# Gather completion tracked per half pair with a bounded run-ahead, and the feature rows of the replicated multiplicand interleaved across partition groups

A Trainium2 kernel in raw Bass, reviewed for correctness before it was run.

## The reference

~~~python
import numpy as np
import jax
import jax.numpy as jnp
def _softmax(x, axis=-1):
    return jax.nn.softmax(x, axis=axis)
def _gelu(x):
    return jax.nn.gelu(x, approximate=True)
def _silu(x):
    return jax.nn.silu(x)
def _sigmoid(x):
    return jax.nn.sigmoid(x)
def _layernorm(x, axis=-1, eps=1e-05):
    m = jnp.mean(x, axis=axis, keepdims=True)
    v = jnp.var(x, axis=axis, keepdims=True)
    return (x - m) / jnp.sqrt(v + eps)
def _scatter_add(tgt, idx, src, axis=0):
    return tgt.at[idx].add(src)
def _segment_sum(src, seg, n):
    return jax.ops.segment_sum(src, seg, n)
kernel_name = 'mk_dlrm_tower_d1_rec_r8_ea4f64'
def setup_inputs(seed: int=0):
    np.random.seed(seed)
    _w = jnp.asarray
    def _rec_inputs():
        import jax
        import jax.numpy as jnp
        _tk = jax.random.key(seed)
        dense_ctx = jax.random.normal(jax.random.fold_in(_tk, 190), (1024, 16), jnp.float32)
        ids = jnp.stack([jax.random.randint(jax.random.fold_in(_tk, 200 + f), (1024,), 0, v, jnp.int32) for f, v in enumerate([1000, 12500, 125000, 12500, 125000, 1250, 1000, 1000, 1250, 125000, 1000, 12500, 125000, 125000, 1000, 1250, 125000, 12500, 125000, 12500, 1000, 12500, 125000, 125000, 125000, 1000, 125000, 1000, 1250, 1000, 125000, 12500])], axis=1)
        tbl_0 = 0.05 * jax.random.normal(jax.random.fold_in(_tk, 500 + 0), (1000, 16), jnp.float32)
        tbl_1 = 0.05 * jax.random.normal(jax.random.fold_in(_tk, 500 + 1), (12500, 16), jnp.float32)
        tbl_2 = 0.05 * jax.random.normal(jax.random.fold_in(_tk, 500 + 2), (125000, 16), jnp.float32)
        tbl_3 = 0.05 * jax.random.normal(jax.random.fold_in(_tk, 500 + 3), (12500, 16), jnp.float32)
        tbl_4 = 0.05 * jax.random.normal(jax.random.fold_in(_tk, 500 + 4), (125000, 16), jnp.float32)
        tbl_5 = 0.05 * jax.random.normal(jax.random.fold_in(_tk, 500 + 5), (1250, 16), jnp.float32)
        tbl_6 = 0.05 * jax.random.normal(jax.random.fold_in(_tk, 500 + 6), (1000, 16), jnp.float32)
        tbl_7 = 0.05 * jax.random.normal(jax.random.fold_in(_tk, 500 + 7), (1000, 16), jnp.float32)
        tbl_8 = 0.05 * jax.random.normal(jax.random.fold_in(_tk, 500 + 8), (1250, 16), jnp.float32)
        tbl_9 = 0.05 * jax.random.normal(jax.random.fold_in(_tk, 500 + 9), (125000, 16), jnp.float32)
        tbl_10 = 0.05 * jax.random.normal(jax.random.fold_in(_tk, 500 + 10), (1000, 16), jnp.float32)
        tbl_11 = 0.05 * jax.random.normal(jax.random.fold_in(_tk, 500 + 11), (12500, 16), jnp.float32)
        tbl_12 = 0.05 * jax.random.normal(jax.random.fold_in(_tk, 500 + 12), (125000, 16), jnp.float32)
        tbl_13 = 0.05 * jax.random.normal(jax.random.fold_in(_tk, 500 + 13), (125000, 16), jnp.float32)
        tbl_14 = 0.05 * jax.random.normal(jax.random.fold_in(_tk, 500 + 14), (1000, 16), jnp.float32)
        tbl_15 = 0.05 * jax.random.normal(jax.random.fold_in(_tk, 500 + 15), (1250, 16), jnp.float32)
        tbl_16 = 0.05 * jax.random.normal(jax.random.fold_in(_tk, 500 + 16), (125000, 16), jnp.float32)
        tbl_17 = 0.05 * jax.random.normal(jax.random.fold_in(_tk, 500 + 17), (12500, 16), jnp.float32)
        tbl_18 = 0.05 * jax.random.normal(jax.random.fold_in(_tk, 500 + 18), (125000, 16), jnp.float32)
        tbl_19 = 0.05 * jax.random.normal(jax.random.fold_in(_tk, 500 + 19), (12500, 16), jnp.float32)
        tbl_20 = 0.05 * jax.random.normal(jax.random.fold_in(_tk, 500 + 20), (1000, 16), jnp.float32)
        tbl_21 = 0.05 * jax.random.normal(jax.random.fold_in(_tk, 500 + 21), (12500, 16), jnp.float32)
        tbl_22 = 0.05 * jax.random.normal(jax.random.fold_in(_tk, 500 + 22), (125000, 16), jnp.float32)
        tbl_23 = 0.05 * jax.random.normal(jax.random.fold_in(_tk, 500 + 23), (125000, 16), jnp.float32)
        tbl_24 = 0.05 * jax.random.normal(jax.random.fold_in(_tk, 500 + 24), (125000, 16), jnp.float32)
        tbl_25 = 0.05 * jax.random.normal(jax.random.fold_in(_tk, 500 + 25), (1000, 16), jnp.float32)
        tbl_26 = 0.05 * jax.random.normal(jax.random.fold_in(_tk, 500 + 26), (125000, 16), jnp.float32)
        tbl_27 = 0.05 * jax.random.normal(jax.random.fold_in(_tk, 500 + 27), (1000, 16), jnp.float32)
        tbl_28 = 0.05 * jax.random.normal(jax.random.fold_in(_tk, 500 + 28), (1250, 16), jnp.float32)
        tbl_29 = 0.05 * jax.random.normal(jax.random.fold_in(_tk, 500 + 29), (1000, 16), jnp.float32)
        tbl_30 = 0.05 * jax.random.normal(jax.random.fold_in(_tk, 500 + 30), (125000, 16), jnp.float32)
        tbl_31 = 0.05 * jax.random.normal(jax.random.fold_in(_tk, 500 + 31), (12500, 16), jnp.float32)
        _rk = jax.random.fold_in(_tk, 7)
        W_top1 = 0.0693375 * jax.random.normal(jax.random.fold_in(_tk, 801), (208, 512), jnp.float32)
        W_top2 = 0.0441942 * jax.random.normal(jax.random.fold_in(_tk, 802), (512, 256), jnp.float32)
        W_top3 = 0.0625 * jax.random.normal(jax.random.fold_in(_tk, 803), (256, 1), jnp.float32)
        b_top1 = jnp.zeros((512,), jnp.float32)
        b_top2 = jnp.zeros((256,), jnp.float32)
        return (dense_ctx, ids, tbl_0, tbl_1, tbl_2, tbl_3, tbl_4, tbl_5, tbl_6, tbl_7, tbl_8, tbl_9, tbl_10, tbl_11, tbl_12, tbl_13, tbl_14, tbl_15, tbl_16, tbl_17, tbl_18, tbl_19, tbl_20, tbl_21, tbl_22, tbl_23, tbl_24, tbl_25, tbl_26, tbl_27, tbl_28, tbl_29, tbl_30, tbl_31, W_top1, b_top1, W_top2, b_top2, W_top3)
    dense_ctx, ids, tbl_0, tbl_1, tbl_2, tbl_3, tbl_4, tbl_5, tbl_6, tbl_7, tbl_8, tbl_9, tbl_10, tbl_11, tbl_12, tbl_13, tbl_14, tbl_15, tbl_16, tbl_17, tbl_18, tbl_19, tbl_20, tbl_21, tbl_22, tbl_23, tbl_24, tbl_25, tbl_26, tbl_27, tbl_28, tbl_29, tbl_30, tbl_31, W_top1, b_top1, W_top2, b_top2, W_top3 = _rec_inputs()
    def _L0_rec_setup():
        import jax, jax.numpy as jnp
        import numpy as np
        B, M, D = (2048, 32, 16)
        LAYERS = [64, 64, 64]
        key = jax.random.key(seed)
        ks = jax.random.split(key, 4)
        inp = {'embeddings': jax.random.normal(ks[0], (B, M, D), dtype=jnp.float32)}
        hk_1 = M
        for i, hk in enumerate(LAYERS):
            scale = (2.0 / (M * hk_1 + hk)) ** 0.5
            inp[f'W{i}'] = jax.random.normal(ks[i + 1], (M, hk_1, hk), dtype=jnp.float32) * scale
            hk_1 = hk
        return inp
    _L0_rec_all = _L0_rec_setup()
    _L0_rec_in = {k: v for k, v in _L0_rec_all.items() if k in ('W0', 'W1', 'W2')}
    del _L0_rec_all
    return {'dense_ctx': dense_ctx, 'ids': ids, 'tbl_0': tbl_0, 'tbl_1': tbl_1, 'tbl_2': tbl_2, 'tbl_3': tbl_3, 'tbl_4': tbl_4, 'tbl_5': tbl_5, 'tbl_6': tbl_6, 'tbl_7': tbl_7, 'tbl_8': tbl_8, 'tbl_9': tbl_9, 'tbl_10': tbl_10, 'tbl_11': tbl_11, 'tbl_12': tbl_12, 'tbl_13': tbl_13, 'tbl_14': tbl_14, 'tbl_15': tbl_15, 'tbl_16': tbl_16, 'tbl_17': tbl_17, 'tbl_18': tbl_18, 'tbl_19': tbl_19, 'tbl_20': tbl_20, 'tbl_21': tbl_21, 'tbl_22': tbl_22, 'tbl_23': tbl_23, 'tbl_24': tbl_24, 'tbl_25': tbl_25, 'tbl_26': tbl_26, 'tbl_27': tbl_27, 'tbl_28': tbl_28, 'tbl_29': tbl_29, 'tbl_30': tbl_30, 'tbl_31': tbl_31, 'W_top1': W_top1, 'b_top1': b_top1, 'W_top2': W_top2, 'b_top2': b_top2, 'W_top3': W_top3, 'L0_rec_W0': _L0_rec_in['W0'], 'L0_rec_W1': _L0_rec_in['W1'], 'L0_rec_W2': _L0_rec_in['W2']}
def reference(dense_ctx, ids, tbl_0, tbl_1, tbl_2, tbl_3, tbl_4, tbl_5, tbl_6, tbl_7, tbl_8, tbl_9, tbl_10, tbl_11, tbl_12, tbl_13, tbl_14, tbl_15, tbl_16, tbl_17, tbl_18, tbl_19, tbl_20, tbl_21, tbl_22, tbl_23, tbl_24, tbl_25, tbl_26, tbl_27, tbl_28, tbl_29, tbl_30, tbl_31, W_top1, b_top1, W_top2, b_top2, W_top3, L0_rec_W0, L0_rec_W1, L0_rec_W2):
    import jax
    import jax.numpy as jnp
    def _L0_rec_ref(embeddings, W0, W1, W2):
        import jax, jax.numpy as jnp
        import numpy as np
        B, M, D = (2048, 32, 16)
        LAYERS = [64, 64, 64]
        x0 = embeddings
        xk = x0
        outs = []
        for W in (W0, W1, W2):
            xk = jax.nn.relu(jnp.einsum('bmd,bhd,mhk->bkd', x0, xk, W))
            outs.append(jnp.sum(xk, axis=2))
        return jnp.concatenate(outs, axis=1)
    e = jnp.stack([tbl_0[ids[:, 0]], tbl_1[ids[:, 1]], tbl_2[ids[:, 2]], tbl_3[ids[:, 3]], tbl_4[ids[:, 4]], tbl_5[ids[:, 5]], tbl_6[ids[:, 6]], tbl_7[ids[:, 7]], tbl_8[ids[:, 8]], tbl_9[ids[:, 9]], tbl_10[ids[:, 10]], tbl_11[ids[:, 11]], tbl_12[ids[:, 12]], tbl_13[ids[:, 13]], tbl_14[ids[:, 14]], tbl_15[ids[:, 15]], tbl_16[ids[:, 16]], tbl_17[ids[:, 17]], tbl_18[ids[:, 18]], tbl_19[ids[:, 19]], tbl_20[ids[:, 20]], tbl_21[ids[:, 21]], tbl_22[ids[:, 22]], tbl_23[ids[:, 23]], tbl_24[ids[:, 24]], tbl_25[ids[:, 25]], tbl_26[ids[:, 26]], tbl_27[ids[:, 27]], tbl_28[ids[:, 28]], tbl_29[ids[:, 29]], tbl_30[ids[:, 30]], tbl_31[ids[:, 31]]], axis=1)
    z = _L0_rec_ref(e, L0_rec_W0, L0_rec_W1, L0_rec_W2)
    z = z.reshape(z.shape[0], -1)
    h = jnp.concatenate([z, dense_ctx], axis=1)
    h = jnp.maximum(h @ W_top1 + b_top1, 0.0)
    h = jnp.maximum(h @ W_top2 + b_top2, 0.0)
    y = h @ W_top3
    return y
_drawn_inputs = setup_inputs
def setup_inputs(seed=0):
    import zlib
    import numpy as np
    out = dict(_drawn_inputs(seed))
    spreads = {'b_top1': (0.0, 2.0), 'b_top2': (0.0, 0.8)}
    factors = {'tbl_0': 8.0,
     'tbl_1': 8.0,
     'tbl_2': 8.0,
     'tbl_3': 8.0,
     'tbl_4': 8.0,
     'tbl_5': 8.0,
     'tbl_6': 8.0,
     'tbl_7': 8.0,
     'tbl_8': 8.0,
     'tbl_9': 8.0,
     'tbl_10': 8.0,
     'tbl_11': 8.0,
     'tbl_12': 8.0,
     'tbl_13': 8.0,
     'tbl_14': 8.0,
     'tbl_15': 8.0,
     'tbl_16': 8.0,
     'tbl_17': 8.0,
     'tbl_18': 8.0,
     'tbl_19': 8.0,
     'tbl_20': 8.0,
     'tbl_21': 8.0,
     'tbl_22': 8.0,
     'tbl_23': 8.0,
     'tbl_24': 8.0,
     'tbl_25': 8.0,
     'tbl_26': 8.0,
     'tbl_27': 8.0,
     'tbl_28': 8.0,
     'tbl_29': 8.0,
     'tbl_30': 8.0,
     'tbl_31': 8.0,
     'L0_rec_W0': 3.639,
     'L0_rec_W1': 8.0,
     'L0_rec_W2': 8.0,
     'dense_ctx': 7.584}
    for name, (base, spread) in spreads.items():
        noise = np.random.default_rng([zlib.crc32(name.encode()), seed]).standard_normal(out[name].shape)
        drawn = base * np.exp(spread * noise) if base else spread * noise
        out[name] = jnp.asarray(drawn.astype(out[name].dtype))
    for name, factor in factors.items():
        out[name] = (out[name] * factor).astype(out[name].dtype)
    return out
~~~

## The kernel before

This version passed the check below.

~~~python
from contextlib import ExitStack
import concourse.bass as bass
from concourse import mybir
F32 = mybir.dt.float32
I32 = mybir.dt.int32
U32 = mybir.dt.uint32
ALU = mybir.AluOpType
RELU = mybir.ActivationFunctionType.Relu
SQUARE = mybir.ActivationFunctionType.Square
AX_X = mybir.AxisListType.X
B, M, D = 1024, 32, 16
K = 64
Q = 4
CHUNK = 512
PAIR = 2 * CHUNK
NP = B * D // PAIR
BP = PAIR // D
BC = CHUNK // D
GPP = BP // Q
T = M // Q
ST = 4
XT = 2
QB = 2
RING = 4
POOL_RING = 2
M_BUFS = 3
POOL_FROM = 3
F1, F2 = 512, 256
NCTX = 16
SLOTS = [(1, 0)]
for _p in range(1, NP):
    SLOTS += [(1, _p), (2, _p - 1)]
SLOTS += [(2, NP - 1)]
NS = len(SLOTS)
SLOT_OF = {s: i for i, s in enumerate(SLOTS)}
def v0_units(i):
    return 3 if i >= POOL_FROM else 4
UNIT_BASE = [0]
for _i in range(NS):
    UNIT_BASE.append(UNIT_BASE[-1] + v0_units(_i) + 4)
SUMS_AT = [(3, 5), (4, 6)] + [(0, 3)] * NS
POOL_SEQ = [("x", 2)]
for _i in range(POOL_FROM, NS):
    POOL_SEQ.append(("u", _i))
    if SLOTS[_i][0] == 1 and SLOTS[_i][1] + 1 < NP:
        POOL_SEQ.append(("x", SLOTS[_i][1] + 1))
POOL_AT = {s: i for i, s in enumerate(POOL_SEQ)}
def build(nc, ids, limits, tables, wa, wb, wd, sel, selt, w1, w2, wt1, bt1, wt2, bt2, wt3, dense, out):
    ctx = ExitStack()
    with ctx:
        def sb(name, shape, dt=F32):
            return ctx.enter_context(nc.sbuf_tensor(name, shape, dt))
        def pb(name, shape):
            return ctx.enter_context(nc.psum_tensor(name, shape, F32))
        def sem(name):
            return ctx.enter_context(nc.semaphore(name))
        x0_dram = nc.dram_tensor("x0_scratch", [NP, 2 * M, PAIR], F32).ap()
        ids_sb = sb("ids_sb", [128, NP * GPP], I32)
        lim_sb = sb("lim_sb", [128, 2])
        rows_sb = sb("rows_sb", [128, NP * GPP], U32)
        gath = [sb(f"gath{i}", [128, GPP, D]) for i in range(2)]
        x0c = [sb(f"x0c{i}", [2 * M, CHUNK]) for i in range(2)]
        x_rep = sb("x_rep", [128, PAIR])
        x_rot = sb("x_rot", [128, XT, PAIR])
        xsq = sb("xsq", [2 * M, CHUNK])
        sums_sq = sb("sums_sq", [128, QB, PAIR])
        m_rep = sb("m_rep", [128, M_BUFS * T, PAIR])
        wa_sb = sb("wa_sb", [128, ST, K])
        wb_sb = sb("wb_sb", [128, ST, K])
        w0_sb = sb("w0_sb", [128, ST, K])
        wd_sb = sb("wd_sb", [2 * M, K])
        wdiag_sb = sb("wdiag_sb", [2 * M, K])
        sel_sb = sb("sel_sb", [2 * M, QB, 128])
        selt_sb = sb("selt_sb", [128, QB, 2 * M])
        w_sb = [None, sb("w1_sb", [128, 2, T, K]), sb("w2_sb", [128, 2, T, K])]
        b1_sb = sb("b1_sb", [128, F1 // 128])
        b2_sb = sb("b2_sb", [128, F2 // 128])
        wt3_sb = sb("wt3_sb", [128, F2 // 128])
        state = [sb(f"state{l}", [128, CHUNK]) for l in range(3)]
        z_sb = [sb(f"z{l}_sb", [128, NP, BC]) for l in range(3)]
        xb = [sb(f"xb{i}", [128, PAIR]) for i in range(2)]
        prod = sb("prod", [128, RING, 2, PAIR])
        prod_pool = sb("prod_pool", [128, POOL_RING, 2, PAIR])
        spare = (NP - 3) % M_BUFS * T
        z01 = m_rep[:, spare, :]
        z2c = m_rep[0:K + NCTX, spare + 1, :]
        wt2_sb = m_rep[:, spare + 2, :].rearrange("p (c f) -> p c f", f=F2)
        wt1a = m_rep[:, spare + 3, 0:F1]
        wt1b = m_rep[0:K + NCTX, spare + 3, F1:2 * F1]
        h1 = prod[:, 0:2, :, :].rearrange("p a b c -> p (a b) c")
        h2 = prod[:, 2, :, :]
        y_sb = prod[0:1, 3, 0, :]
        rep = [pb(f"rep{v}", [128, PAIR]) for v in range(2)]
        acc1 = pb("acc1", [128, CHUNK])
        acc2 = pb("acc2", [128, CHUNK])
        pair_sum = pb("pair_sum", [128, PAIR])
        acc0 = pair_sum[:, 0:CHUNK]
        acc_of = [acc0, acc1, acc2]
        top = [rep[0][:, 0:CHUNK], rep[0][:, CHUNK:PAIR], rep[1][:, 0:CHUNK], rep[1][:, CHUNK:PAIR]]
        ids_in = sem("ids_in")
        w0_in = sem("w0_in")
        w1_in = sem("w1_in")
        w2_in = sem("w2_in")
        top_in = sem("top_in")
        rows_ready = sem("rows_ready")
        w0_summed = sem("w0_summed")
        w0_ready = sem("w0_ready")
        diag_summed = sem("diag_summed")
        diag_ready = sem("diag_ready")
        gathered = [sem(f"gathered{i}") for i in range(2)]
        x0_stored = sem("x0_stored")
        x0c_in = [sem(f"x0c_in{i}") for i in range(2)]
        x_in = sem("x_in")
        m_in = [[sem(f"m_in{i}_{j}") for j in range(T // 2)] for i in range(M_BUFS)]
        sums_ready = sem("sums_ready")
        sq_ready = sem("sq_ready")
        sq_used = sem("sq_used")
        xsq_ready = sem("xsq_ready")
        first_x = sem("first_x")
        first_rep = sem("first_rep")
        l0_done = sem("l0_done")
        rep0_ready = sem("rep0_ready")
        rep1_ready = sem("rep1_ready")
        xb_ready = sem("xb_ready")
        unit_ready = sem("unit_ready")
        unit_used = sem("unit_used")
        pool_ready = sem("pool_ready")
        pool_used = sem("pool_used")
        state_ready = [sem(f"state_ready{l}") for l in range(3)]
        z_ready = [sem(f"z_ready{l}") for l in range(3)]
        z_in = [sem(f"z_in{i}") for i in range(2)]
        top_ready = sem("top_ready")
        top_read = sem("top_read")
        y_ready = sem("y_ready")
        out_done = sem("out_done")
        def after(eng, s, count):
            if count > 0:
                eng.wait_ge(s, count)
        def m_tiles(p, t, n):
            first = p % M_BUFS * T + t
            return m_rep[:, first:first + n, :]
        def m_loaded(eng, p, j):
            eng.wait_ge(m_in[p % M_BUFS][j], 16 * Q * (p // M_BUFS + 1))
        def x_multiplied(eng, p):
            if p < 2:
                eng.wait_ge(first_x, p + 1)
            else:
                eng.wait_ge(pool_ready, POOL_AT[("x", p)] + 1)
        def slot_read(eng, i):
            eng.wait_ge(unit_ready, UNIT_BASE[i + 1])
            if i >= POOL_FROM:
                eng.wait_ge(pool_ready, POOL_AT[("u", i)] + 1)
        block = ctx.enter_context(nc.Block())
        @block.sync
        def _(sp):
            sp.dma_start(ids_sb[:, :], ids).then_inc(ids_in, 16)
            sp.dma_start(lim_sb[:, :], limits).then_inc(ids_in, 16)
            for p in range(NP):
                sp.wait_ge(gathered[p % 2], 16 * GPP * (p // 2 + 1))
                dst = x0_dram[p].rearrange("(again m) c -> again (m c)", again=2).rearrange("again (r c) -> r again c", c=PAIR // Q)
                src = gath[p % 2][:, :, :].rearrange("r g d -> r (g d)")
                sp.dma_start(dst, src[:, None, :].to_broadcast([128, 2, PAIR // Q])).then_inc(x0_stored, 16)
                sp.wait_ge(x0_stored, 16 * (p + 1))
                after(sp, l0_done, p - 1)
                for a in range(2):
                    sp.dma_start(x0c[p % 2][M * a:M * a + M, :],
                                 x0_dram[p, 0:M, CHUNK * a:CHUNK * a + CHUNK]).then_inc(x0c_in[p % 2], 16)
                if p > 0:
                    x_multiplied(sp, p - 1)
                rows = x0_dram[p, 0:1, :]
                src = bass.AP(rows.tensor, rows.offset, [[PAIR, M], [0, Q], [1, PAIR]])
                sp.dma_start(x_rep[:, :], src).then_inc(x_in, 16)
                for t in range(XT):
                    rows = x0_dram[p, 1 + Q * t:2 + Q * t, :]
                    src = bass.AP(rows.tensor, rows.offset, [[PAIR, M], [PAIR, Q], [1, PAIR]])
                    sp.dma_start(x_rot[:, t, :], src).then_inc(x_in, 16)
                if p >= M_BUFS:
                    slot_read(sp, SLOT_OF[(2, p - M_BUFS)])
                for j in range(T // 2):
                    for q in range(Q):
                        m = T * q + 2 * j
                        rows = x0_dram[p, m:m + 1, :]
                        src = bass.AP(rows.tensor, rows.offset, [[0, M], [1, 2 * PAIR]])
                        dst = m_tiles(p, 2 * j, 2)[M * q:M * q + M]
                        sp.dma_start(dst, src).then_inc(m_in[p % M_BUFS][j], 16)
            slot_read(sp, SLOT_OF[(2, NP - 3)])
            for src, dst in ((wt1[0:2 * K, :], wt1a), (wt1[2 * K:3 * K + NCTX, :], wt1b), (wt2, wt2_sb), (wt3, wt3_sb[:, :]),
                             (bt1, b1_sb[:, :]), (bt2, b2_sb[:, :]), (dense, z2c[K:K + NCTX, :])):
                sp.dma_start(dst, src).then_inc(top_in, 16)
            for half in range(2):
                ps = slice(NP // 2 * half, NP // 2 * half + NP // 2)
                for l, dst in ((0, z01[0:K, :]), (1, z01[K:2 * K, :]), (2, z2c[0:K, :])):
                    sp.wait_ge(z_ready[l], ps.stop)
                    v = dst.rearrange("k (p a b) -> k p a b", a=2, b=BC)
                    for a in range(2):
                        sp.dma_start(v[:, ps, a, :], z_sb[l][K * a:K * a + K, ps, :]).then_inc(z_in[half], 16)
            sp.wait_ge(y_ready, Q)
            sp.dma_start(out.rearrange("b one -> one b"), y_sb).then_inc(out_done, 16)
            sp.wait_ge(out_done, 16)
        @block.gpsimd
        def _(pool):
            def gather(first, count):
                for n in range(first, min(first + count, NP * GPP)):
                    p, g = n // GPP, n % GPP
                    if g == 0:
                        after(pool, x0_stored, 16 * (p - 1))
                    pool.indirect_dma_start(
                        out=gath[p % 2][:, g, :], out_offset=None, in_=tables,
                        in_offset=bass.IndirectOffsetOnAxis(ap=rows_sb[:, n:n + 1], axis=0),
                    ).then_inc(gathered[p % 2], 16)
            def product(at, in0, in1):
                if at < POOL_RING:
                    pool.wait_ge(l0_done, at + 1)
                else:
                    pool.wait_ge(pool_used, at - POOL_RING + 1)
                nc.gpsimd.tensor_tensor(prod_pool[:, at % POOL_RING], in0, in1[:, None, :].to_broadcast([128, 2, PAIR]),
                                        ALU.mult).then_inc(pool_ready, 1)
            def layer0_product(p):
                pool.wait_ge(x_in, 16 * (1 + XT) * (p + 1))
                product(POOL_AT[("x", p)], x_rot[:, :, :], x_rep)
            def unit(i):
                l, p = SLOTS[i]
                m_loaded(pool, p, T // 2 - 1)
                pool.wait_ge(xb_ready, i - POOL_FROM + 1)
                product(POOL_AT[("u", i)], m_tiles(p, T - 2, 2), xb[i % 2])
            pool.wait_ge(rows_ready, 1)
            gather(0, 56)
            layer0_product(2)
            gather(56, 16)
            ahead = 72
            for i in range(POOL_FROM, NS):
                l, p = SLOTS[i]
                if l == 1:
                    unit(i)
                    gather(ahead, 4)
                    if p + 1 < NP:
                        layer0_product(p + 1)
                    gather(ahead + 4, 2)
                    ahead += 6
                else:
                    gather(ahead, 5)
                    unit(i)
                    gather(ahead + 5, 5)
                    ahead += 10
        @block.vector
        def _(dve):
            dve.wait_ge(ids_in, 32)
            nc.vector.tensor_scalar(rows_sb[:, :], ids_sb[:, :], lim_sb[:, 0:1], lim_sb[:, 1:2],
                                    ALU.min, ALU.add).then_inc(rows_ready, 1)
            dve.wait_ge(w0_in, 5 * 16)
            nc.vector.tensor_tensor(w0_sb[:, 0:XT, :], wa_sb[:, 0:XT, :], wb_sb[:, 0:XT, :], ALU.add)
            nc.vector.tensor_tensor(wa_sb[:, XT:ST, :], wa_sb[:, XT:ST, :], wb_sb[:, XT:ST, :], ALU.add).then_inc(w0_summed, 1)
            dve.wait_ge(w0_summed, 1)
            nc.vector.tensor_scalar(w0_sb[:, XT:ST, :], wa_sb[:, XT:ST, :], 0.5, None, ALU.mult).then_inc(w0_ready, 1)
            dve.wait_ge(diag_summed, 1)
            nc.vector.tensor_tensor(wdiag_sb[:, :], wd_sb[:, :], acc1[0:2 * M, 0:K], ALU.subtract).then_inc(diag_ready, 1)
            def first_layer0(p):
                dve.wait_ge(x_in, 16 * (1 + XT) * (p + 1))
                nc.vector.tensor_tensor(prod_pool[:, p], x_rot[:, :, :], x_rep[:, None, :].to_broadcast([128, XT, PAIR]),
                                        ALU.mult).then_inc(first_x, 1)
            def unit(number, in0, in1):
                after(dve, unit_used, number - RING + 1)
                nc.vector.tensor_tensor(prod[:, number % RING], in0, in1[:, None, :].to_broadcast([128, 2, PAIR]),
                                        ALU.mult).then_inc(unit_ready, 1)
            def sum_d(l, p):
                dve.wait_ge(state_ready[l], p + 1)
                nc.vector.tensor_reduce(out=z_sb[l][:, p, :], in_=state[l][:, :].rearrange("k (b d) -> k b d", d=D),
                                        op=ALU.add, axis=AX_X).then_inc(z_ready[l], 1)
            first_layer0(0)
            dve.wait_ge(state_ready[0], 1)
            for v in range(2):
                for q in range(Q):
                    last = nc.vector.tensor_copy(rep[v][M * q:M * q + M, CHUNK:PAIR], state[0][K + M * v:K + M * v + M, :])
                last.then_inc(first_rep, 1)
            for i, (l, p) in enumerate(SLOTS):
                base, nv = UNIT_BASE[i], v0_units(i)
                if i >= POOL_FROM:
                    dve.wait_ge(xb_ready, i - POOL_FROM + 1)
                else:
                    dve.wait_ge(rep0_ready, i + 1)
                if i == 0:
                    dve.wait_ge(first_rep, 1)
                for u in range(nv):
                    m_loaded(dve, p, u)
                    unit(base + u, m_tiles(p, 2 * u, 2), rep[0])
                    if u == 1 and l == 1 and p < 2:
                        sum_d(0, p)
                    if u == 1 and l == 1 and p > 0:
                        sum_d(1, p - 1)
                dve.wait_ge(rep1_ready, i + 1)
                if i == 0:
                    dve.wait_ge(first_rep, 2)
                for u in range(T // 2):
                    m_loaded(dve, p, u)
                    unit(base + nv + u, m_tiles(p, 2 * u, 2), rep[1])
                    if i == 0 and u == 0:
                        first_layer0(1)
                    if u == 0 and l == 2 and p + 2 < NP:
                        sum_d(0, p + 2)
                    if u == 1 and l == 2 and p > 0:
                        sum_d(2, p - 1)
                    if u == 1 and i == NS - 1:
                        sum_d(1, NP - 1)
            sum_d(2, NP - 1)
            dve.wait_ge(top_ready, 2 * (F1 + F2) // 128 + 1)
            for j in range(2, Q):
                nc.vector.tensor_copy(y_sb[:, B // Q * j:B // Q * j + B // Q],
                                      top[0][M * j:M * j + 1, 0:B // Q]).then_inc(y_ready, 1)
        @block.scalar
        def _(act):
            for src, dst, signal in ((wa, wa_sb[:, :, :], w0_in), (wb, wb_sb[:, :, :], w0_in), (wd, wd_sb[:, :], w0_in),
                                     (selt, selt_sb[:, :, :], w0_in), (sel, sel_sb[:, :, :], w0_in),
                                     (w1, w_sb[1][:, :, :, :], w1_in), (w2, w_sb[2][:, :, :, :], w2_in)):
                act.dma_start(dst, src).then_inc(signal, 16)
            def relu_state(l, p):
                after(act, z_ready[l], p)
                if l < 2 and p > 0:
                    act.wait_ge(rep1_ready, SLOT_OF[(l + 1, p - 1)] + 1)
                nc.scalar.activation(state[l][:, :], acc_of[l][:, :], RELU).then_inc(state_ready[l], 1)
            def relu_slot(i):
                act.wait_ge(unit_used, UNIT_BASE[i + 1])
                if i >= POOL_FROM:
                    act.wait_ge(pool_used, POOL_AT[("u", i)] + 1)
                relu_state(*SLOTS[i])
            def relu0(p):
                act.wait_ge(l0_done, p + 1)
                relu_state(0, p)
            def square_x(p):
                act.wait_ge(x0c_in[p % 2], 32 * (p // 2 + 1))
                after(act, l0_done, p)
                nc.scalar.activation(xsq[:, :], x0c[p % 2][:, :], SQUARE).then_inc(xsq_ready, 1)
            def square(p, t):
                act.wait_ge(sums_ready, QB * p + t + 1)
                after(act, sq_used, p)
                nc.scalar.activation(sums_sq[:, t, :], pair_sum[:, :], SQUARE).then_inc(sq_ready, 1)
            def replicate(i, v, chunks=2):
                l, p = SLOTS[i]
                act.wait_ge(state_ready[l - 1], p + 1)
                for a in range(chunks):
                    for q in range(Q):
                        last = nc.scalar.copy(rep[v][M * q:M * q + M, CHUNK * a:CHUNK * a + CHUNK],
                                              state[l - 1][K * a + M * v:K * a + M * v + M, :])
                last.then_inc(rep1_ready if v else rep0_ready, 1)
            def copy_xb(i):
                if i < POOL_FROM:
                    return
                act.wait_ge(rep0_ready, i + 1)
                if i - 2 >= POOL_FROM:
                    act.wait_ge(pool_ready, POOL_AT[("u", i - 2)] + 1)
                nc.scalar.copy(xb[i % 2][:, :], rep[0][:, :]).then_inc(xb_ready, 1)
            square_x(0)
            square(0, 0)
            square(0, 1)
            relu0(0)
            replicate(0, 0, 1)
            replicate(0, 1, 1)
            for i, (l, p) in enumerate(SLOTS):
                nxt = p + 1 if l == 1 and p + 1 < NP else None
                if i > 0:
                    act.wait_ge(unit_ready, UNIT_BASE[i])
                    replicate(i, 1)
                if i == 0:
                    square_x(1)
                    square(1, 0)
                    square(1, 1)
                    relu0(1)
                elif i > 1 and nxt is not None:
                    square_x(nxt)
                    square(nxt, 0)
                if l == 2 and p + 2 < NP:
                    relu0(p + 2)
                at_once = 0 < i < NS - 1 and SLOTS[i + 1] == (2, SLOTS[i - 1][1])
                if at_once:
                    relu_slot(i - 1)
                if i + 1 < NS:
                    act.wait_ge(unit_ready, UNIT_BASE[i] + v0_units(i))
                    replicate(i + 1, 0)
                    copy_xb(i + 1)
                if i == 1:
                    square_x(nxt)
                    square(nxt, 0)
                    square(nxt, 1)
                elif i > 1 and nxt is not None:
                    square(nxt, 1)
                if i > 0 and not at_once:
                    relu_slot(i - 1)
            relu_slot(NS - 1)
            act.wait_ge(top_in, 7 * 16)
            g = 0
            for half in range(2):
                for mt in range(F1 // 128):
                    act.wait_ge(top_ready, g + 1)
                    nc.scalar.activation(h1[:, mt, CHUNK * half:CHUNK * half + CHUNK], top[g % 4], RELU,
                                         bias=b1_sb[:, mt:mt + 1]).then_inc(top_read, 1)
                    g += 1
            for half in range(2):
                for mt in range(F2 // 128):
                    act.wait_ge(top_ready, g + 1)
                    nc.scalar.activation(h2[:, mt, CHUNK * half:CHUNK * half + CHUNK], top[g % 4], RELU,
                                         bias=b2_sb[:, mt:mt + 1]).then_inc(top_read, 1)
                    g += 1
            act.wait_ge(top_ready, g + 1)
            for j in range(2):
                nc.scalar.copy(y_sb[:, B // Q * j:B // Q * j + B // Q],
                               top[0][M * j:M * j + 1, 0:B // Q]).then_inc(y_ready, 1)
        @block.tensor
        def _(pe):
            def pair_sums(p, t):
                n = QB * p + t
                pe.wait_ge(x0c_in[p % 2], 32 * (p // 2 + 1))
                if t == 0:
                    after(pe, state_ready[0], p)
                else:
                    pe.wait_ge(sq_ready, n)
                for a in range(2):
                    last = nc.tensor.matmul(pair_sum[:, CHUNK * a:CHUNK * a + CHUNK], sel_sb[M * a:M * a + M, t, :],
                                            x0c[p % 2][M * a:M * a + M, :], start=True, stop=True)
                last.then_inc(sums_ready, 1)
            def layer0(p):
                pe.wait_ge(sq_ready, QB * p + QB)
                for t in range(QB):
                    for a in range(2):
                        last = nc.tensor.matmul(acc0[K * a:K * a + K, :], w0_sb[:, XT + t, :],
                                                sums_sq[:, t, CHUNK * a:CHUNK * a + CHUNK], start=t == 0, stop=False)
                last.then_inc(sq_used, 1)
                x_multiplied(pe, p)
                at = p if p < 2 else POOL_AT[("x", p)] % POOL_RING
                for t in range(XT):
                    for a in range(2):
                        last = nc.tensor.matmul(acc0[K * a:K * a + K, :], w0_sb[:, t, :],
                                                prod_pool[:, at, t, CHUNK * a:CHUNK * a + CHUNK], start=False, stop=False)
                if p >= 2:
                    last.then_inc(pool_used, 1)
                pe.wait_ge(xsq_ready, p + 1)
                for a in range(2):
                    last = nc.tensor.matmul(acc0[K * a:K * a + K, :], wdiag_sb[M * a:M * a + M, :],
                                            xsq[M * a:M * a + M, :], start=False, stop=True)
                last.then_inc(l0_done, 1)
            def unit(acc, src, ws, start, stop, used):
                for k, w in enumerate(ws):
                    for a in range(2):
                        last = nc.tensor.matmul(acc[K * a:K * a + K, :], w, src[:, k, CHUNK * a:CHUNK * a + CHUNK],
                                                start=start and k == 0, stop=stop and k == 1)
                last.then_inc(used, 1)
            pe.wait_ge(w0_ready, 1)
            for t in range(QB):
                last = nc.tensor.matmul(acc1[0:2 * M, 0:K], selt_sb[:, t, :], w0_sb[:, XT + t, :], start=t == 0, stop=t == QB - 1)
            last.then_inc(diag_summed, 1)
            pair_sums(0, 0)
            pair_sums(0, 1)
            pe.wait_ge(diag_ready, 1)
            layer0(0)
            pe.wait_ge(w1_in, 16)
            pe.wait_ge(w2_in, 16)
            for i, (l, p) in enumerate(SLOTS):
                base, nv = UNIT_BASE[i], v0_units(i)
                acc, w = acc_of[l], w_sb[l]
                pooled = i >= POOL_FROM
                after(pe, state_ready[l], p)
                for n in range(nv + 4):
                    pe.wait_ge(unit_ready, base + n + 1)
                    v, u = (0, n) if n < nv else (1, n - nv)
                    unit(acc, prod[:, (base + n) % RING], [w[:, v, 2 * u + k, :] for k in range(2)],
                         n == 0, not pooled and n == nv + 3, unit_used)
                    if l == 1 and p + 1 < NP and n in SUMS_AT[i]:
                        pair_sums(p + 1, SUMS_AT[i].index(n))
                    if i == 0 and n == 6:
                        layer0(1)
                if pooled:
                    at = POOL_AT[("u", i)]
                    pe.wait_ge(pool_ready, at + 1)
                    unit(acc, prod_pool[:, at % POOL_RING], [w[:, 0, T - 2 + k, :] for k in range(2)], False, True, pool_used)
                if i > 0 and l == 1 and p + 1 < NP:
                    layer0(p + 1)
            pe.wait_ge(top_in, 7 * 16)
            g = 0
            for half in range(2):
                pe.wait_ge(z_in[half], 6 * 16)
                cols = slice(CHUNK * half, CHUNK * half + CHUNK)
                for mt in range(F1 // 128):
                    f = slice(128 * mt, 128 * mt + 128)
                    after(pe, top_read, g - 3)
                    nc.tensor.matmul(top[g % 4], wt1a[:, f], z01[:, cols], start=True, stop=False)
                    nc.tensor.matmul(top[g % 4], wt1b[:, f], z2c[:, cols], start=False, stop=True).then_inc(top_ready, 1)
                    g += 1
            for half in range(2):
                cols = slice(CHUNK * half, CHUNK * half + CHUNK)
                for mt in range(F2 // 128):
                    pe.wait_ge(top_read, max(g - 3, (half + 1) * (F1 // 128)))
                    for kt in range(F1 // 128):
                        last = nc.tensor.matmul(top[g % 4], wt2_sb[:, kt, 128 * mt:128 * mt + 128], h1[:, kt, cols],
                                                start=kt == 0, stop=kt == F1 // 128 - 1)
                    last.then_inc(top_ready, 1)
                    g += 1
            pe.wait_ge(top_read, g)
            for kt in range(F2 // 128):
                for j in range(Q):
                    last = nc.tensor.matmul(top[0][M * j:M * j + 1, 0:B // Q], wt3_sb[:, kt:kt + 1],
                                            h2[:, kt, B // Q * j:B // Q * j + B // Q],
                                            start=kt == 0, stop=kt == F2 // 128 - 1)
            last.then_inc(top_ready, 1)
def kernel(**inputs):
    import numpy as np
    import concourse.bacc as bacc
    from concourse.bass_utils import run_bass_kernel_spmd
    nc = bacc.Bacc("TRN2", target_bir_lowering=False, num_devices=1)
    tbls = [np.asarray(inputs[f"tbl_{f}"]) for f in range(M)]
    sizes = np.array([t.shape[0] for t in tbls])
    firsts = np.concatenate([[0], np.cumsum(sizes)[:-1]])
    w0 = np.asarray(inputs["L0_rec_W0"])
    k = np.arange(1, M // 2 + 1).reshape(ST, 1, Q) + np.zeros((1, M, 1), int)
    m = np.arange(M).reshape(1, M, 1) + np.zeros((ST, 1, Q), int)
    pm, ph = m.ravel(), (m + k).ravel() % M
    twice = (k.ravel() < M // 2).astype(np.float32)[:, None]
    def by_pair(a):
        return a.reshape(ST, 128, K).transpose(1, 0, 2)
    sel = np.zeros((M, ST * 128), np.float32)
    sel[pm, np.arange(ST * 128)] = 1
    sel[ph, np.arange(ST * 128)] = 1
    sel = sel.reshape(M, ST, 128)[:, XT:]
    def by_tile(w):
        return np.asarray(w).reshape(Q, T, 2, M, K).transpose(0, 3, 2, 1, 4).reshape(128, 2, T, K)
    def by_column(v, n):
        return np.asarray(v).reshape(n, 128).T
    ids = np.asarray(inputs["ids"]).reshape(NP, Q, GPP, M).transpose(3, 1, 0, 2).reshape(128, -1)
    args = {
        "ids": ids,
        "limits": np.repeat(np.stack([sizes - 1, firsts], 1).astype(np.float32), Q, axis=0),
        "tables": np.concatenate(tbls, axis=0),
        "wa": by_pair(w0[pm, ph]),
        "wb": by_pair(np.where(twice, w0[ph, pm], np.zeros_like(w0[ph, pm]))),
        "wd": np.tile(w0[np.arange(M), np.arange(M)], (2, 1)),
        "sel": np.tile(sel, (2, 1, 1)),
        "selt": np.tile(sel.transpose(2, 1, 0), (1, 1, 2)),
        "w1": by_tile(inputs["L0_rec_W1"]),
        "w2": by_tile(inputs["L0_rec_W2"]),
        "wt1": np.asarray(inputs["W_top1"]),
        "bt1": by_column(inputs["b_top1"], F1 // 128),
        "wt2": np.asarray(inputs["W_top2"]).reshape(F1 // 128, 128, F2).transpose(1, 0, 2),
        "bt2": by_column(inputs["b_top2"], F2 // 128),
        "wt3": by_column(inputs["W_top3"], F2 // 128),
        "dense": np.asarray(inputs["dense_ctx"]).T,
    }
    arrays, aps = {}, []
    for name, a in args.items():
        a = np.ascontiguousarray(a)
        arrays[f"in_{name}"] = a
        aps.append(nc.dram_tensor(f"in_{name}", a.shape, mybir.dt.from_np(a.dtype), kind="ExternalInput").ap())
    aps.append(nc.dram_tensor("out_y", (B, 1), F32, kind="ExternalOutput").ap())
    build(nc, *aps)
    r = run_bass_kernel_spmd(nc, [arrays], core_ids=[0])
    return r.results[0]["out_y"]
~~~

## The change

The embedding gathers of each pair now report to two semaphores, one per half of eight gathers. Before GpSimd starts a half, it waits for the half two places back, so at most two halves are in flight; the store to the DRAM scratch waits for both halves of its pair. Separately, the replicated rows in `m_rep` change from a blocked layout, feature `T*q + t`, to an interleaved one, feature `Q*t + q`. `by_tile` rearranges the layer weights to match.

~~~diff
--- before.py
+++ after.py
@@ -24,8 +24,9 @@
 RING = 4
 POOL_RING = 2
 M_BUFS = 3
 POOL_FROM = 3
+HG = GPP // 2
 F1, F2 = 512, 256
 NCTX = 16
 SLOTS = [(1, 0)]
 for _p in range(1, NP):
@@ -106,9 +107,9 @@
         w0_summed = sem("w0_summed")
         w0_ready = sem("w0_ready")
         diag_summed = sem("diag_summed")
         diag_ready = sem("diag_ready")
-        gathered = [sem(f"gathered{i}") for i in range(2)]
+        gathered = [[sem(f"gathered{i}_{h}") for h in range(2)] for i in range(2)]
         x0_stored = sem("x0_stored")
         x0c_in = [sem(f"x0c_in{i}") for i in range(2)]
         x_in = sem("x_in")
         m_in = [[sem(f"m_in{i}_{j}") for j in range(T // 2)] for i in range(M_BUFS)]
@@ -138,8 +139,10 @@
                 eng.wait_ge(s, count)
         def m_tiles(p, t, n):
             first = p % M_BUFS * T + t
             return m_rep[:, first:first + n, :]
+        def half_landed(eng, p, h):
+            eng.wait_ge(gathered[p % 2][h], 16 * HG * (p // 2 + 1))
         def m_loaded(eng, p, j):
             eng.wait_ge(m_in[p % M_BUFS][j], 16 * Q * (p // M_BUFS + 1))
         def x_multiplied(eng, p):
             if p < 2:
@@ -155,9 +158,10 @@
         def _(sp):
             sp.dma_start(ids_sb[:, :], ids).then_inc(ids_in, 16)
             sp.dma_start(lim_sb[:, :], limits).then_inc(ids_in, 16)
             for p in range(NP):
-                sp.wait_ge(gathered[p % 2], 16 * GPP * (p // 2 + 1))
+                for h in range(2):
+                    half_landed(sp, p, h)
                 dst = x0_dram[p].rearrange("(again m) c -> again (m c)", again=2).rearrange("again (r c) -> r again c", c=PAIR // Q)
                 src = gath[p % 2][:, :, :].rearrange("r g d -> r (g d)")
                 sp.dma_start(dst, src[:, None, :].to_broadcast([128, 2, PAIR // Q])).then_inc(x0_stored, 16)
                 sp.wait_ge(x0_stored, 16 * (p + 1))
@@ -177,11 +181,11 @@
                 if p >= M_BUFS:
                     slot_read(sp, SLOT_OF[(2, p - M_BUFS)])
                 for j in range(T // 2):
                     for q in range(Q):
-                        m = T * q + 2 * j
+                        m = Q * 2 * j + q
                         rows = x0_dram[p, m:m + 1, :]
-                        src = bass.AP(rows.tensor, rows.offset, [[0, M], [1, 2 * PAIR]])
+                        src = bass.AP(rows.tensor, rows.offset, [[0, M], [Q * PAIR, 2], [1, PAIR]])
                         dst = m_tiles(p, 2 * j, 2)[M * q:M * q + M]
                         sp.dma_start(dst, src).then_inc(m_in[p % M_BUFS][j], 16)
             slot_read(sp, SLOT_OF[(2, NP - 3)])
             for src, dst in ((wt1[0:2 * K, :], wt1a), (wt1[2 * K:3 * K + NCTX, :], wt1b), (wt2, wt2_sb), (wt3, wt3_sb[:, :]),
@@ -203,12 +207,16 @@
                 for n in range(first, min(first + count, NP * GPP)):
                     p, g = n // GPP, n % GPP
                     if g == 0:
                         after(pool, x0_stored, 16 * (p - 1))
+                    if g == 0 or g == HG:
+                        h = n // HG - 2
+                        if h >= 0:
+                            half_landed(pool, h // 2, h % 2)
                     pool.indirect_dma_start(
                         out=gath[p % 2][:, g, :], out_offset=None, in_=tables,
                         in_offset=bass.IndirectOffsetOnAxis(ap=rows_sb[:, n:n + 1], axis=0),
-                    ).then_inc(gathered[p % 2], 16)
+                    ).then_inc(gathered[p % 2][g // HG], 16)
             def product(at, in0, in1):
                 if at < POOL_RING:
                     pool.wait_ge(l0_done, at + 1)
                 else:
@@ -518,9 +526,9 @@
     sel[pm, np.arange(ST * 128)] = 1
     sel[ph, np.arange(ST * 128)] = 1
     sel = sel.reshape(M, ST, 128)[:, XT:]
     def by_tile(w):
-        return np.asarray(w).reshape(Q, T, 2, M, K).transpose(0, 3, 2, 1, 4).reshape(128, 2, T, K)
+        return np.asarray(w).reshape(T, Q, 2, M, K).transpose(1, 3, 2, 0, 4).reshape(128, 2, T, K)
     def by_column(v, n):
         return np.asarray(v).reshape(n, 128).T
     ids = np.asarray(inputs["ids"]).reshape(NP, Q, GPP, M).transpose(3, 1, 0, 2).reshape(128, -1)
     args = {
~~~

## The check

The check is the build for the chip, then a run in the instruction-level simulator with its race detector on. The run must end, and the outputs must be finite and agree with the reference within bounds. The ways it can end:

A. it passes
B. a data race: two accesses to the same memory (SBUF, PSUM or DRAM) that nothing orders, a PSUM bank conflict among them
C. a semaphore race: a wait that different increments can meet, or an increment or clear that is not ordered with a wait and can change what the wait sees
D. deadlock or hang: instructions wait on each other for ever, whether the build finds the cycle, the simulator stops, or the run times out
E. NaN or inf turns up in an output or on the way
F. wrong values: finite, but they differ from the reference by more than the check allows
G. a read of memory that was never written or still holds another tile's data, or an access out of bounds
H. the build refuses the kernel: no space, an operand or instruction that the hardware rules do not allow, or a check of the builder such as low-precision accumulation
I. the chip stops the program with an error

## The review, before the run

**Gather semaphores, counts.** GPP is 16 and HG is 8. Each `gathered[p % 2][g // HG]` gets 8 × 16 = 128 per pair of its parity. `half_landed` waits for `16 * HG * (p // 2 + 1)`, which is 128 for p = 0 and 1, 256 for p = 2 and 3, and 1024 for the last two pairs. SP waits on both halves before it reads `gath[p % 2]`. Together these cover the 16 gathers that the old single wait covered.

**Can another pair's increments meet a wait?** Pair p+2 shares the semaphores of pair p. Its first gather sits behind `after(pool, x0_stored, 16 * (p - 1))`, which for pair p+2 means the store of pair p has finished. SP issues that store only after both half waits, so no increment of pair p+2 can help an SP wait for pair p. The g == 8 half follows g == 0 in GpSimd's program order, so it has the same protection. The Trainium skill ("DMA: Bandwidth & Descriptors") warns that transfers sharing a semaphore can satisfy a partial count early. Here every threshold is the full sum of everything issued so far on that semaphore.

**GpSimd's new wait.** `h = n // HG - 2` is negative for n = 0 and 8.
- At n = 16 it is 0, which waits for pair 0, half 0 (n = 0..7).
- At n = 24 it waits for pair 0, half 1.
- At n = 32 it waits for pair 1, half 0.
- At n = 56 it is 5, which waits for pair 2, half 1 (n = 40..47).
- At n = 64 it waits for pair 3, half 0 (n = 48..55).

The awaited gathers were always issued earlier on the same engine. Increments of pair p+2 on the same semaphore come later in GpSimd's order than this wait.

**Deadlock.** An issued gather needs only `rows_sb`, already waited for through `rows_ready`, so the new waits resolve without another engine. The `x0_stored` waits and the places of `gather(...)` between products are unchanged. `gather(0, 56)` still issues all of pair 2 before `layer0_product(2)` waits for its `x_in`. No new cycle between engines appears.

**Reuse of `gath`.** A write for pair p follows the finished store of pair p−2, as before. The extra waits only add order.

**New feature layout, source.** For tiles 2j and 2j+1 the pattern starts at row `Q * 2 * j + q` and steps `Q * PAIR`, giving rows 8j+q and 8j+4+q. The largest is 27 + 4 = 31, inside the 64 rows of `x0_dram[p]`. Over all j and q, each of the 32 features appears once. The pattern is [32, 2, 1024], the shape of `dst`. The destination keeps partitions in dim 0, and the repeated read with step 0 is on the source.

**New layout, weights.** `reshape(T, Q, 2, M, K)` splits the feature as 4t+q and the state row as 32v+h. `transpose(1, 3, 2, 0, 4)` gives partition 32q+h, then v, t, k. `m_rep` holds x0[4t+q] on that partition, and `rep[v]` holds state row 32v+h. Vector units and GpSimd units both take tiles 2u and 2u+1 with `w[:, v, 2 * u + k, :]`, so the convention agrees in layers 1 and 2.

**Other users.** Layer 0 reads `x_rep`, `x_rot` and `x0c`, and is untouched. The top tower reuses `m_rep` storage without caring about feature order.

**`m_in` counts.** There are still four transfers of 16 per j and pair, and `m_loaded` waits for `16 * Q * (p // M_BUFS + 1)`. The guard before a refill, `slot_read`, is unchanged.

**PSUM, numerics, build.** Matmul groups, flags and banks are unchanged. Only the order of the fp32 feature sum moves, which is rounding level. Two more semaphores leave the total below the 256 on the core, of which some are reserved. No use of the old flat `gathered` list remains.

The place that deserves the least trust is the wait in `gather`, because semaphores shared across pairs and the index `h` must agree. The numbers above close it.

A 93%, B 1.5%, C 2%, D 1%, E 0.3%, F 1%, G 0.4%, H 0.6%, I 0.2%
Forecast: A

## The result

The version passed the check. It also gave the right result on a Trainium2 chip.

## An earlier try

An earlier version of this change failed with a semaphore race:

~~~text
SemaphoreRace: Pool (I-563) waits for semaphore $110 gathered0 >= 16, which can be met by Pool (I-527) (incremented it to 16) and also by Pool (I-560) (incremented it to 192): on hardware the wait may pass after either.
~~~

From that version to this one:

~~~diff
--- before.py
+++ after.py
@@ -25,7 +25,7 @@
 POOL_RING = 2
 M_BUFS = 3
 POOL_FROM = 3
-IN_FLIGHT = 12
+HG = GPP // 2
 F1, F2 = 512, 256
 NCTX = 16
 SLOTS = [(1, 0)]
@@ -108,7 +108,7 @@
         w0_ready = sem("w0_ready")
         diag_summed = sem("diag_summed")
         diag_ready = sem("diag_ready")
-        gathered = [sem(f"gathered{i}") for i in range(2)]
+        gathered = [[sem(f"gathered{i}_{h}") for h in range(2)] for i in range(2)]
         x0_stored = sem("x0_stored")
         x0c_in = [sem(f"x0c_in{i}") for i in range(2)]
         x_in = sem("x_in")
@@ -140,6 +140,8 @@
         def m_tiles(p, t, n):
             first = p % M_BUFS * T + t
             return m_rep[:, first:first + n, :]
+        def half_landed(eng, p, h):
+            eng.wait_ge(gathered[p % 2][h], 16 * HG * (p // 2 + 1))
         def m_loaded(eng, p, j):
             eng.wait_ge(m_in[p % M_BUFS][j], 16 * Q * (p // M_BUFS + 1))
         def x_multiplied(eng, p):
@@ -157,7 +159,8 @@
             sp.dma_start(ids_sb[:, :], ids).then_inc(ids_in, 16)
             sp.dma_start(lim_sb[:, :], limits).then_inc(ids_in, 16)
             for p in range(NP):
-                sp.wait_ge(gathered[p % 2], 16 * GPP * (p // 2 + 1))
+                for h in range(2):
+                    half_landed(sp, p, h)
                 dst = x0_dram[p].rearrange("(again m) c -> again (m c)", again=2).rearrange("again (r c) -> r again c", c=PAIR // Q)
                 src = gath[p % 2][:, :, :].rearrange("r g d -> r (g d)")
                 sp.dma_start(dst, src[:, None, :].to_broadcast([128, 2, PAIR // Q])).then_inc(x0_stored, 16)
@@ -205,13 +208,14 @@
                     p, g = n // GPP, n % GPP
                     if g == 0:
                         after(pool, x0_stored, 16 * (p - 1))
-                    if n >= IN_FLIGHT:
-                        landed = n - IN_FLIGHT
-                        pool.wait_ge(gathered[landed // GPP % 2], 16 * (landed // GPP // 2 * GPP + landed % GPP + 1))
+                    if g == 0 or g == HG:
+                        h = n // HG - 2
+                        if h >= 0:
+                            half_landed(pool, h // 2, h % 2)
                     pool.indirect_dma_start(
                         out=gath[p % 2][:, g, :], out_offset=None, in_=tables,
                         in_offset=bass.IndirectOffsetOnAxis(ap=rows_sb[:, n:n + 1], axis=0),
-                    ).then_inc(gathered[p % 2], 16)
+                    ).then_inc(gathered[p % 2][g // HG], 16)
             def product(at, in0, in1):
                 if at < POOL_RING:
                     pool.wait_ge(l0_done, at + 1)
~~~

## Why

The gather waits are the riskiest place, and the earlier try decides what they need. It kept one semaphore per pair parity and, with `IN_FLIGHT = 12`, waited before gather n for gather n − 12. At n = 12 that is `landed = 0` and a wait for 16. Gathers 0 to 11 had all been issued on `gathered[0]` by then, up to 12 × 16 = 192. The tool names these two values: I-527 "incremented it to 16" and I-560 "incremented it to 192". A count of 16 out of a possible 192 does not say which gather landed.

On the gather semaphores the passing version waits only for full sums. Each half of each pair parity has its own semaphore, through `.then_inc(gathered[p % 2][g // HG], 16)`, and `half_landed` waits for `16 * HG * (p // 2 + 1)`. At n = 16 the awaited value is 128, and `gathered[0][0]` has had exactly the eight gathers n = 0..7 issued on it. None can be missing. The next gathers on that semaphore are n = 32..39, later in GpSimd's program.

SP's waits come from another engine, so program order alone does not help there. What helps is `after(pool, x0_stored, 16 * (p - 1))`. For pair p + 2 it requires 16 × (p + 1), which means the stores of pairs 0 to p are done. SP issues the store of pair p only after both of its half waits. So no increment of pair p + 2 can meet an SP wait for pair p. The same line keeps pair p + 2 from overwriting `gath[p % 2]` before it is stored.

The new waits form no cycle. The gathers awaited were issued earlier by GpSimd and need nothing later from it or from another engine.

Small slips that would break it (all not run):
- Halves counted on one semaphore per parity, with the wait at n = 16 for 128. Sixteen gathers are then outstanding, and any increments adding up to 128 meet the wait. This is the earlier fault with larger numbers.
- SP waiting for the first half only. That count covers only the gathers issued up to g = 7. The store could then read rows of the second half that had not landed.

In the earlier try the racing wait served only to limit run-ahead. SP's full wait and `x0_stored` still guarded the data in `gath`. Whether that version would have given right values is not run.

The feature layout holds because both sides moved together. The source `[[0, M], [Q * PAIR, 2], [1, PAIR]]` from row `Q * 2 * j + q` puts feature 4t + q into partition group q, tile t. `reshape(T, Q, 2, M, K).transpose(1, 3, 2, 0, 4)` puts the weight of feature 4t + q at partition 32q + h, tile t. The highest row read is 31. Keeping the old `by_tile` would pair the products of every feature but 0 and 31 with another feature's weights and give finite wrong values (not run). Counts on `m_in` are unchanged, with four transfers per j.

The evidence does not separate the two edits. The earlier try stopped at the race, and both tries carry the layout change, so only the passing run and the chip result speak for the values. No timing is shown, so what the limit or the layout does for speed is open.

## On a chip

A simulator pass does not by itself show that the Pool queue copes with the indirect gathers outstanding at once; the Trainium skill ("Debugging Trainium Hangs") lists too many descriptors on that queue as a cause of hangs. The code limits this to two halves, 16 gathers, and the one chip result shown was right. How close that is to any limit is not shown.

## The review in hindsight

The forecast of a pass was right. The deciding step was the sentence "Here every threshold is the full sum of everything issued so far on that semaphore", backed by "Increments of pair p+2 on the same semaphore come later in GpSimd's order than this wait". That is exactly the property the earlier try lacked: there the wait was for 16 while up to 192 was outstanding.

The review also treated the two waiters separately. It used GpSimd's own order for the waits inside `gather`, and the `x0_stored` line for SP's waits. Program order alone would not have covered SP.

The layout check followed one feature index through source, partition group and weight, and checked the largest row, which is what the right values rest on. It listed the trips n = 16 to 64 only in part, but the formula is the same for the rest, so this is no real flaw.

## What to carry to other kernels

When a wait is added to limit how many DMAs are in flight, compare its threshold with everything that may have been issued on that semaphore by then. If the threshold is less than the full sum and nothing orders the transfers among themselves, several increments can meet it and the wait does not prove that a particular transfer has landed. Group the transfers, give each group that can be outstanding its own semaphore, and wait for whole groups. For a waiter on another engine, also find the line that holds back the next user of the semaphore.
